# A change to a kernel

A Trainium2 kernel in raw Bass. Each change is traced through the code before it is run; then its result is given, and at the end why.

## The inputs

From the reference program:

~~~python
kernel_name = 'mk_gnn_preln_d2_gnn_r8_3df9b3'
~~~

The reference program's inputs, by name, type and shape:

~~~text
x: float32 [6250, 128]
src: int32 [106250]
dst: int32 [106250]
edge_attr_128: float32 [106250, 128]
L0_gnn_W_l1: float32 [128, 128]
L0_gnn_b_l1: float32 [128]
L0_gnn_W_r1: float32 [128, 128]
L0_gnn_W_l2: float32 [128, 128]
L0_gnn_b_l2: float32 [128]
L0_gnn_W_r2: float32 [128, 128]
L0_gnn_W_l3: float32 [128, 128]
L0_gnn_b_l3: float32 [128]
L0_gnn_W_r3: float32 [128, 128]
L1_gnn_mw1: float32 [256, 128]
L1_gnn_mb1: float32 [128]
L1_gnn_uw1: float32 [256, 128]
L1_gnn_ub1: float32 [128]
L1_gnn_uw2: float32 [128, 128]
L1_gnn_ub2: float32 [128]
~~~

## The kernel

This version passes the check below. Parts that the changes do not touch are left out, as marked.

~~~python
from contextlib import ExitStack
import concourse.bass as bass
from concourse import mybir
F32 = mybir.dt.float32
BF16 = mybir.dt.bfloat16
F16 = mybir.dt.float16
I32 = mybir.dt.int32
U32 = mybir.dt.uint32
ALU = mybir.AluOpType
ACT = mybir.ActivationFunctionType
AX_X = mybir.AxisListType.X
P = 128
N = 6250
D = 128
E = 106250
EPS = 1e-5
NTILE = -(-N // P)
NP = NTILE * P
JC = 4
CH = JC * P
NCH = -(-NTILE // JC)
JL = NTILE - (NCH - 1) * JC
BT = 3
W = 31
NT = -(-E // (P * BT)) * BT
NB = NT // BT
EP = NT * P
PAD_DST = 8191
HOTS = 6
SUM_BANKS = [2, 5, 5, 3]
NPRE = 4
AHEAD = 3
EDGE_BANKS = 4
NEF = 6
ADD_LAG = 3
HALF = 2 * BT
NHALF = -(-NT // HALF)
CW = 10
GT = 12
G = 100
RG = 5
NR = 9
R0 = 7
NG = NR * RG
NC = NG * GT
SPLIT = R0 * RG * GT
KW = NTILE * CW
KEYS = KW + NTILE
KS = KEYS + KEYS % 2
LB = 6
NPAIR = 6
NBANK = 4
FAR = 1.0e6
PIECE = [10, 10, 10, 10, 9]
NPIECE = len(PIECE)
RING = 2
DB = 2
DEGREE_AT = [12, 19, 26, 33, 40, 46]
ADD_AT = [2, 4, 6, 8, 10]
NA = NP + G
assert sum(PIECE) == NTILE and KW <= 512 and RG * G <= 512 and NC * P <= E and GT % BT == 0 and GT % LB == 0
assert len(DEGREE_AT) * DB == GT and len(ADD_AT) == RG and ADD_AT[-1] < DEGREE_AT[0] and PAD_DST >= NP + W
ROUNDS = [R0, NR, NR, 0]
ROUNDS_BEFORE = [sum(ROUNDS[:l]) for l in range(4)]
FIRST = [r * RG * GT // BT for r in ROUNDS]
BLOCKS = [NB - f for f in FIRST]
BLOCKS_BEFORE = [sum(BLOCKS[:l]) for l in range(5)]
STEPS = [r * NTILE for r in ROUNDS]
LEAD, STEP_NUM, STEP_DEN = 90, 7, 10
BLOCK_FROM, BLOCK_NUM, BLOCK_DEN, BLOCK_TAIL = 13, 4, 1, 4
def steps_done(l, i):
    if l > 0:
        return i + 1
    counting = max(0, min(i, NC - 1) - LEAD + 1) * STEP_NUM // STEP_DEN
    return min(STEPS[0], counting + max(0, i - NC + 1))
ROUNDS_COUNTING = -(-steps_done(0, NC - 1) // NTILE)
def block_tick(l, n):
    if l > 0:
        return (n + 2) * STEPS[l] // (BLOCKS[l] + 1) - 1
    i = BLOCK_FROM + n * BLOCK_NUM // BLOCK_DEN
    in_count = (NC - BLOCK_FROM) * BLOCK_DEN // BLOCK_NUM
    return i if n < in_count else NC + BLOCK_TAIL * (n - in_count + 1)
TICKS = [NC + STEPS[0] - steps_done(0, NC - 1), STEPS[1], STEPS[2], 0]
assert all(block_tick(l, BLOCKS[l] - 1) < TICKS[l] and steps_done(l, TICKS[l] - 1) == STEPS[l] for l in range(3))
def ticks(l):
    n = 0
    for i in range(TICKS[l]):
        n0 = n
        while n < BLOCKS[l] and block_tick(l, n) <= i:
            n += 1
        yield i, range(n0, n), range(steps_done(l, i - 1) if i else 0, steps_done(l, i))
EARLY = 3
LAPS = 7
def chunk_sem(c):
    return c if c < EARLY else EARLY + (c - EARLY) // 2
CHUNK_SEMS = chunk_sem(NCH - 1) + 1
OWN_FIRST, OWN_EVERY = 36, 15
OWN = list(range(OWN_FIRST, NB, OWN_EVERY))
POOLED = [n for n in range(NB) if n not in OWN]
SLAB = 7
NSLAB = NTILE // SLAB
SLABS = 3
assert NSLAB * SLAB == NTILE and 2 * NSLAB < OWN_EVERY and OWN_FIRST - OWN_EVERY - 5 >= NCH + 3
def slab_tick(k, i):
    return OWN[k] - OWN_EVERY + 2 * i
def slabs_at(at):
    return [(k, i) for k in range(len(OWN)) for i in range(NSLAB) if slab_tick(k, i) == at]
def pooled(n):
    return sum(1 for m in OWN if m < n) * -1 + n
def slot(l, n):
    g = BLOCKS_BEFORE[l] + n
    return g % LAPS, g // LAPS
def after(eng, sem, value):
    if value > 0:
        eng.wait_ge(sem, value)
def staggered(*stages):
    for at in range(NCH + max(lag for lag, _ in stages)):
        for lag, stage in stages:
            if 0 <= at - lag < NCH:
                c = at - lag
                stage(c, c % 2, JC if c < NCH - 1 else JL)
def gnn_kernel(nc, x, src_t, src_row, dst_t, dst_first, tile_first, edge_T, WlT, bl, WrT, mw1, mb1, uw1, ub1, uw2, ub2, out):
    with ExitStack() as ctx:
        def sb(name, shape, dt=F32):
            return ctx.enter_context(nc.sbuf_tensor(name, shape, dt))
        def sem(name):
            return ctx.enter_context(nc.semaphore(name))
        bank = [ctx.enter_context(nc.psum_tensor(f"bank{b}", [P, 512], F32)) for b in range(8)]
        table = [nc.dram_tensor(f"table{l}", [NP, D if l == 3 else 3 * D], F32 if l == 3 else BF16).ap() for l in range(4)]
        counts = nc.dram_tensor("counts", [NG, P, NTILE * G], F16).ap()
        ident = sb("ident", [P, P])
        ones_h = sb("ones_h", [P, P], BF16)
        iota_f = sb("iota_f", [P, P])
        iota_h = sb("iota_h", [P, KS], F16)
        wl = sb("wl", [P, 3, D])
        wr = sb("wr", [P, 3, D])
        mw = sb("mw", [P, 2, D])
        uw = sb("uw", [P, 2, D])
        uw2_sb = sb("uw2_sb", [P, D])
        bcol = sb("bcol", [P, 4])
        mb1_all = sb("mb1_all", [P, 1, D])
        ub2_all = sb("ub2_all", [P, 1, D])
# ... lines 143 to 157 left out
        acc = sb("acc", [P, 2, NA])
# ... lines 159 to 166 left out
        PIECES, PAIRS, LOWS, DEGS = RING * RG * PIECE[0] * G, NPAIR * KS, 2 * LB * P, DB * RG * G
# ... lines 168 to 172 left out
        EF, PRE = NEF * HALF * P, NPRE * BT * D
        efT = region[:, 0:2 * EF].bitcast(F32).rearrange("p (q n) -> p q n", q=NEF)
        pre = region[:, 2 * EF:2 * EF + 2 * PRE].bitcast(F32).rearrange("p (q n) -> p q n", q=NPRE)
        msg = region[:, 2 * EF + 2 * PRE:2 * EF + 4 * PRE].bitcast(F32).rearrange("p (q t d) -> p q t d", q=NPRE, t=BT)
        scratch = region[:, :].bitcast(I32)
        wides = [KS, NT, NT, NC, NC, NC + 2, NC, NC, NC, NC, NT, NT]
        iota_i, dst_i, first_i, src_high, src_low, start_i, own_i, carry_i, offset_i, valid_i, outside_i, real_i = (
            scratch[:, sum(wides[:n]):sum(wides[:n + 1])] for n in range(len(wides)))
        start_f, own, carry, offset, valid, outside, real = (
            a.bitcast(F32) for a in (start_i, own_i, carry_i, offset_i, valid_i, outside_i, real_i))
        rest_rows = gath[:, 0:2 * JC, :].rearrange("p (q j) d -> p q j d", q=2)
        dense_sum = sb("dense_sum", [P, RG * G])
        SHARED = 2 * NTILE * G
        shared = sb("shared", [P, SHARED], F16)
        stage = shared[:, :].rearrange("p (g h w) -> p g h w", g=2, h=NTILE)
        rows, z_rows, hn, xin = (shared[:, n * 2 * 2 * CH:(n + 1) * 2 * 2 * CH].bitcast(F32).rearrange("p (q j d) -> p q j d", q=2, j=JC)
                                 for n in range(4))
        z = z_rows.rearrange("p q j d -> p q (j d)")
        EB = BT * P
        slab = shared[:, 0:SLABS * SLAB * EB].bitcast(BF16).rearrange("p (q h e) -> p q h e", q=SLABS, h=SLAB)
        own_high = shared[:, 8192:8192 + EB]
        own_src = shared[:, 8192 + EB:8192 + 3 * EB].bitcast(I32)
        own_low_i, own_high_i, own_off = key[:, 0:EB].bitcast(I32), dense_sum[:, 0:EB].bitcast(I32), low[:, 0:EB]
        assert SLABS * SLAB * EB <= 8192 and 8192 + 3 * EB <= SHARED
        stats = sb("stats", [P, 2, JC, 6])
        meanvar = sb("meanvar", [P, 2, JC, 2])
# ... lines 199 to 211 left out
        PREP_PLACES, PREP_LEFT = 8, 40
# ... lines 213 to 231 left out
        dense_added = sem("dense_added")
        ef_in = [sem(f"ef_in{q}") for q in range(NEF)]
        edge_mm = sem("edge_mm")
        pre_ready = sem("pre_ready")
        msg_ready = sem("msg_ready")
        own_src_in = sem("own_src_in")
        own_step = sem("own_step")
        slab_ready = sem("slab_ready")
        slab_used = sem("slab_used")
        u_in = [sem(f"u_in{q}") for q in range(2)]
        acc_zeroed = sem("acc_zeroed")
        degree_zeroed = sem("degree_zeroed")
        out_written = [sem("out_written0"), sem("out_written1")]
        table_in = [[sem(f"table_in{l}_{q}") for q in range(2)] for l in range(4)]
        x_chunk_in = [sem(f"x_chunk_in{c}") for c in range(CHUNK_SEMS)]
        x_in = [sem("x_in0"), sem("x_in1")]
        LN = ["stats_ready", "var_ready", "std_ready", "rstd_ready", "y_ready", "hn_ready", "turned", "hT_ready"]
        CONV = ["agg_ready", "z_mm", "z_ready", "turned", "rows_ready", "res_ready"]
        PARTS = ["part0_ready", "part1_ready", "rest_ready", "parts_ready"]
        USED = [LN + PARTS, CONV + PARTS, CONV + PARTS, LN + ["agg_ready", "z_mm", "z_ready", "x1_ready", "hn_turned", "row_mm", "rows_ready", "h_added", "ub2_added"],
                ["z_mm", "z_ready", "row_mm", "rows_ready"]]
        USED[1] = USED[1] + ["sums_done", "degree_ready", "inverse_ready"]
        st = [{n: sem(f"n{k}_{n}") for n in names} for k, names in enumerate(USED)]
        LEFT = ["idx", "gathered", "onehot", "summed", "added"]
        lf = [{n: sem(f"left{l}_{n}") for n in LEFT + (["ef_in", "edge_mm", "pre", "msg"] if l == 3 else [])} for l in range(4)]
        def apart(eng):
            eng.sem_inc(passed, 1)
        def cols(c, n):
            return slice(c * CH, c * CH + n * P)
        def node_rows(t, c, n):
            return t[cols(c, n), :].rearrange("(j p) d -> p j d", p=P)
        def by_tile(b, n):
            return bank[b][:, 0:n * P].rearrange("p (j d) -> p j d", j=n)
        def kept(c, n):
            return acc[:, 1, cols(c, n)].rearrange("p (j d) -> p j d", j=n)
        def kept_rows(c, q, n):
            return kept(c, n)
        def hn_rows(c, q, n):
            return hn[:, q, 0:n]
        def parts_rows(c, q, n):
            return parts[:, c * JC:c * JC + n].rearrange("p j a d -> p j (a d)")
        def rows_rows(c, q, n):
            return rows[:, q, 0:n]
        def count_bank(t):
            return bank[2 + t % NBANK][:, 0:KW].rearrange("p (h w) -> p h w", h=NTILE)
        def sum_bank_of(ordinal):
            counting = ordinal < ROUNDS_COUNTING
            return 6 if counting else 6 - (ordinal - ROUNDS_COUNTING) % 2
        def sum_bank(ordinal):
            return bank[sum_bank_of(ordinal)][:, 0:RG * G]
        def summed_in(l, n):
            return bank[n % SUM_BANKS[l]]
        def edge_bank(n):
            return bank[7] if n in OWN else bank[SUM_BANKS[3] + pooled(n) % EDGE_BANKS]
        def piece_slot(l, r, p):
            x = NPIECE * (ROUNDS_BEFORE[l] + r) + p
            return x, x % RING
        block = ctx.enter_context(nc.Block())
        @block.sync
        def _(sp):
            def load_x_chunk(c):
                n = JC if c < NCH - 1 else JL
                sp.dma_start(kept(c, n), node_rows(x, c, n)).then_inc(x_chunk_in[chunk_sem(c)], 16)
            for c in range(EARLY):
                load_x_chunk(c)
            sp.dma_start(dst_i, dst_t).then_inc(edges_in, 16)
            sp.dma_start(first_i, tile_first.to_broadcast([P, NT])).then_inc(edges_in, 16)
            sp.dma_start(first_row[:, :], dst_first).then_inc(edges_in, 16)
            sp.dma_start(src_sb[:, :], src_t).then_inc(edges_in, 16)
            for c in range(EARLY, NCH):
                load_x_chunk(c)
            for to, of in [(wl[:, :, :], WlT), (wr[:, :, :], WrT), (mw[:, :, :], mw1.rearrange("(t k) m -> k t m", t=2)),
                           (uw[:, :, :], uw1.rearrange("(t k) m -> k t m", t=2)), (uw2_sb[:, :], uw2),
                           (mb1_all[:, 0, :], mb1.rearrange("(o d) -> o d", o=1).to_broadcast([P, D])),
                           (ub2_all[:, 0, :], ub2.rearrange("(o d) -> o d", o=1).to_broadcast([P, D]))]:
                sp.dma_start(to, of).then_inc(consts_in, 16)
            for k in range(4):
                b = ub1 if k == 3 else bl[k]
                sp.dma_start(bcol[:, k:k + 1], b.rearrange("(d o) -> d o", o=1)).then_inc(consts_in, 16)
            def write_table(l, s, ready, of):
                def stage(c, q, n):
                    sp.wait_ge(s[ready], c + 1)
                    sp.dma_start(node_rows(table[l], c, n), of(c, q, n)).then_inc(table_in[l][q], 16)
                return stage
            staggered((0, write_table(0, st[0], "parts_ready", parts_rows)))
            def load_piece(l, r, p):
                at, w = sum(PIECE[:p]), PIECE[p]
                x, q = piece_slot(l, r, p)
                after(sp, piece_used, x - RING + 1)
                sp.dma_start(ring[:, q, :, 0:w * G],
                             counts[bass.ds(RG * r, RG), :, at * G:(at + w) * G].rearrange("b p n -> p b n")
                             ).then_inc(counts_in[q], 16)
            def load_edges(h):
                w = min(HALF, NT - h * HALF) * P
                after(sp, edge_mm, 2 * (h - NEF + 1))
                sp.dma_start(efT[:, h % NEF, 0:w], edge_T[:, bass.ds(h * HALF * P, w)]).then_inc(ef_in[h % NEF], 16)
            for l in range(4):
# ... lines 329 to 340 left out
                else:
# ... lines 342 to 344 left out
                    for h in range(NEF, NHALF):
                        at = 2 * (h - NEF)
                        for c in range(at, min(at + 2, NCH)):
                            n = JC if c < NCH - 1 else JL
                            after(sp, st[2]["rest_ready"], NCH + c - 1 if c > 1 else 0)
                            sp.dma_start(xin[:, c % 2, 0:n], node_rows(table[3], c, n)).then_inc(u_in[c % 2], 16)
                        if own < len(OWN) and at >= slab_tick(own, 0) - 13:
                            after(sp, own_step, 3 * own - 2)
                            sp.dma_start(own_src, src_row[0:1, OWN[own] * EB:(OWN[own] + 1) * EB].to_broadcast([P, EB])).then_inc(own_src_in, 16)
                            own += 1
                        load_edges(h)
                    assert own == len(OWN)
                sp.wait_ge(flag_ready, 1)
                n_left = sp.value_load(left_flag[0:1, 0:1], min_val=0, max_val=EP)
                with sp.If(n_left > 0):
                    s = lf[l]
                    with sp.Fori(0, NT) as t:
                        sp.wait_ge(s["added"], NCH * t + 1)
                        apart(sp)
                        sp.dma_start(idx_left[:, :], src_t[:, bass.ds(t, 1)],
                                     allow_slow_non_contiguous=True).then_inc(s["idx"], 16)
                        if l == 3:
                            sp.dma_start(ef_left, edge_T[:, bass.ds(t * P, P)]).then_inc(s["ef_in"], 16)
                    sp.wait_ge(s["added"], NCH * NT + 1)
                if l < 2:
                    for p in range(RING):
                        load_piece(l + 1, 0, p)
                elif l == 2:
                    sp.wait_ge(piece_used, NPIECE * ROUNDS_BEFORE[3])
                    for h in range(NEF):
                        load_edges(h)
                if l < 2:
                    staggered((0, write_table(l + 1, st[l + 1], "parts_ready", parts_rows)))
                elif l == 2:
                    def load_x(c, q, n):
                        after(sp, st[3]["x1_ready"], c - 1)
                        sp.dma_start(xin[:, q, 0:n], node_rows(x, c, n)).then_inc(x_in[q], 16)
                    staggered((9, write_table(3, st[3], "rows_ready", rows_rows)), (0, load_x))
            def write_out(c, q, n):
                sp.wait_ge(st[4]["rows_ready"], c + 1)
                sp.dma_start(node_rows(out, c, n), rows[:, q, 0:n]).then_inc(out_written[q], 16)
            staggered((0, write_out))
            sp.wait_ge(out_written[0], 16 * -(-NCH // 2))
            sp.wait_ge(out_written[1], 16 * (NCH // 2))
        @block.gpsimd
        def _(pool):
# ... lines 391 to 397 left out
            nc.gpsimd.affine_select(out=ident[:, :], in_=ident[:, :], compare_op=ALU.not_equal, fill=1.0, base=0,
                                    pattern=[[-1, P]], channel_multiplier=1).then_inc(const_built, 1)
            def first_rest(s, of, to):
                def stage(c, q, n):
                    pool.wait_ge(s["part0_ready"], c + 1)
                    after(pool, s["parts_ready"], c - 1)
                    after(pool, s["part1_ready"], c - 1)
                    nc.gpsimd.tensor_tensor(to[:, q, 0:n], of(c, q, n), parts[:, c * JC:c * JC + n, 0, :], ALU.subtract).then_inc(s["rest_ready"], 1)
                return stage
            def third_part(s, of):
                def stage(c, q, n):
                    pool.wait_ge(s["part1_ready"], c + 1)
                    nc.gpsimd.tensor_tensor(parts[:, c * JC:c * JC + n, 2, :], of[:, q, 0:n], parts[:, c * JC:c * JC + n, 1, :],
                                            ALU.subtract).then_inc(s["parts_ready"], 1)
                return stage
            def zero(s):
                def stage(c, q, n):
                    pool.wait_ge(s["z_mm"], c + 1)
                    end = NA if c == NCH - 1 else (c + 1) * CH
                    nc.gpsimd.memset(acc[:, 0, c * CH:end], 0.0).then_inc(acc_zeroed, 1)
                return stage
            def add_h(c, q, n):
                pool.wait_ge(st[3]["hn_ready"], c + 1)
                nc.gpsimd.tensor_tensor(kept(c, n), kept(c, n), hn[:, q, 0:n], ALU.add).then_inc(st[3]["h_added"], 1)
            def add_ub2(c, q, n):
                pool.wait_ge(st[3]["h_added"], c + 1)
                nc.gpsimd.tensor_tensor(kept(c, n), kept(c, n), ub2_all[:, :, :].to_broadcast([P, n, D]), ALU.add).then_inc(st[3]["ub2_added"], 1)
            def at_least_one(c, q, n):
                if c == 0:
                    pool.wait_ge(st[1]["sums_done"], 1)
                to = acc[:, 1, cols(c, n)]
                nc.gpsimd.tensor_scalar(to, to, 1.0, None, ALU.max).then_inc(st[1]["degree_ready"], 1)
            pool.wait_ge(edges_in, 64)
            nc.gpsimd.memset(shared[:, :].bitcast(F32), 0.0).then_inc(starts_ready, 1)
            nc.gpsimd.memset(acc[:, 0, :], 0.0).then_inc(acc_zeroed, NCH)
            for l in range(4):
                if l == 0:
                    staggered((1, third_part(st[0], rest_rows)), (0, first_rest(st[0], kept_rows, rest_rows)))
                    pool.wait_ge(st[0]["parts_ready"], NCH)
                    pool.wait_ge(st[0]["turned"], NCH)
                    nc.gpsimd.memset(acc[:, 1, :], 0.0).then_inc(degree_zeroed, 1)
                elif l == 3:
                    staggered((5, add_ub2), (4, add_h), (0, zero(st[3])))
                elif l == 1:
                    staggered((11, third_part(st[1], hn)), (9, first_rest(st[1], rows_rows, hn)), (8, zero(st[1])), (0, at_least_one))
                else:
                    staggered((3, third_part(st[l], hn)), (0, zero(st[l])))
                pool.wait_ge(table_in[l][0], 16 * -(-NCH // 2))
                pool.wait_ge(table_in[l][1], 16 * (NCH // 2))
                for n in range(BLOCKS[l]):
                    if l == 3 and n in OWN:
                        continue
                    m = pooled(n) if l == 3 else n
                    place, _ = slot(l, m)
                    if l == 3:
                        after(pool, pre_ready, m - LAPS + 1)
                    else:
                        after(pool, block_summed, BLOCKS_BEFORE[l] + n - LAPS + 1)
                    apart(pool)
                    for j in range(BT):
                        t = BT * (FIRST[l] + n) + j
                        pool.indirect_dma_start(
                            out=(gath if l == 3 else gath_parts)[:, BT * place + j, :], out_offset=None, in_=table[l],
                            in_offset=bass.IndirectOffsetOnAxis(ap=src_sb[:, t:t + 1].bitcast(U32), axis=0),
                        ).then_inc(gathered[place], 16)
# ... lines 463 to 474 left out
        def _(act):
            act.wait_ge(const_built, 6)
            nc.scalar.copy(iota_h[:, :], iota_i).then_inc(prep_act, 1)
            def deviation(s):
                def stage(c, q, n):
                    act.wait_ge(s["var_ready"], c + 1)
                    nc.scalar.activation(std[:, q, 0:n], meanvar[:, q, 0:n, 1], ACT.Sqrt, bias=eps_col[:, 0:1]).then_inc(s["std_ready"], 1)
                return stage
            def positive(c, q, n):
                act.wait_ge(st[0]["y_ready"], c + 1)
                for j in range(n):
                    to = kept(c, n)[:, j, :]
                    m = nc.scalar.activation(to, to, ACT.Relu, scale=rstd[:, q, j:j + 1], bias=shift[:, q, j:j + 1])
                m.then_inc(st[0]["hn_ready"], 1)
            def features(s, turned, b):
                def stage(c, q, n):
                    act.wait_ge(s[turned], c + 1)
                    nc.scalar.copy(hT[:, cols(c, n)], bank[b + q][:, 0:n * P]).then_inc(s["hT_ready"], 1)
                return stage
            def second_part(s, of):
                def stage(c, q, n):
                    act.wait_ge(s["rest_ready"], c + 1)
                    nc.scalar.copy(parts[:, c * JC:c * JC + n, 1, :], of[:, q, 0:n]).then_inc(s["part1_ready"], 1)
                return stage
            def first_part(c, q, n):
                act.wait_ge(st[0]["hn_ready"], c + 1)
                nc.scalar.copy(parts[:, c * JC:c * JC + n, 0, :], kept(c, n)).then_inc(st[0]["part0_ready"], 1)
# ... lines 502 to 504 left out
            for l in range(4):
# ... lines 506 to 519 left out
                elif l == 3:
                    def u_first(c):
                        n = JC if c < NCH - 1 else JL
                        act.wait_ge(u_in[c % 2], 16 * (c // 2) + 16)
                        nc.scalar.copy(parts[:, c * JC:c * JC + n, 0, :], xin[:, c % 2, 0:n]).then_inc(st[2]["part0_ready"], 1)
                    def u_second(c):
                        n = JC if c < NCH - 1 else JL
                        act.wait_ge(st[2]["rest_ready"], NCH + c + 1)
                        nc.scalar.copy(parts[:, c * JC:c * JC + n, 1, :], z_rows[:, c % 2, 0:n]).then_inc(st[2]["part1_ready"], 1)
                    for n in range(NB):
# ... lines 530 to 534 left out
                        if n in OWN:
                            act.wait_ge(slab_used, NSLAB * (OWN.index(n) + 1))
                            of = bank[7][:, 0:BT * D]
                        else:
# ... lines 539 to 553 left out
                    def convolved(c, q, n):
                        act.wait_ge(s["z_mm"], c + 1)
                        to = hT[:, cols(c, n)] if l == 0 else z[:, q, 0:n * P]
                        if l == 1:
                            after(act, s["res_ready"], c - 1)
                        nc.scalar.activation(to, bank[q][:, 0:n * P], ACT.Relu, bias=bcol[:, l:l + 1]).then_inc(s["z_ready"], 1)
                    def by_rows(c, q, n):
                        act.wait_ge(s["turned"], c + 1)
                        after(act, s["rest_ready"], c - 1)
                        nc.scalar.copy(rows[:, q, 0:n], by_tile(2 + q, n)).then_inc(s["rows_ready"], 1)
                        nc.scalar.copy(parts[:, c * JC:c * JC + n, 0, :], by_tile(2 + q, n)).then_inc(s["part0_ready"], 1)
# ... lines 565 to 567 left out
                    def convolved(c, q, n):
                        act.wait_ge(s["z_mm"], c + 1)
                        after(act, s["turned"], c - 1)
                        nc.scalar.activation(z[:, q, 0:n * P], bank[q][:, 0:n * P], ACT.Identity, bias=bcol[:, 2:3]).then_inc(s["z_ready"], 1)
                    def normalised(c, q, n):
                        act.wait_ge(s["y_ready"], c + 1)
                        after(act, s["hn_turned"], c - 1)
                        after(act, s["h_added"], c - 1)
                        for j in range(n):
                            m = nc.scalar.activation(hn[:, q, j, :], kept(c, n)[:, j, :], ACT.Relu, scale=rstd[:, q, j:j + 1], bias=shift[:, q, j:j + 1])
                        m.then_inc(s["hn_ready"], 1)
                    staggered((7, features(s, "hn_turned", 4)), (5, normalised), (4, deviation(s)), (0, convolved))
            s = st[4]
            def updated(c, q, n):
                act.wait_ge(s["z_mm"], c + 1)
                after(act, s["row_mm"], c - 1)
                nc.scalar.activation(z[:, q, 0:n * P], bank[q][:, 0:n * P], ACT.Silu, bias=bcol[:, 3:4]).then_inc(s["z_ready"], 1)
            staggered((0, updated))
        @block.tensor
        def _(pe):
            pe.wait_ge(const_built, 6)
            def turn_rows(s, of, turned, b):
                def stage(c, q, n):
                    pe.wait_ge(s["hn_ready"], c + 1)
                    after(pe, s["hT_ready"], c - 1)
                    for j in range(n):
                        m = nc.tensor.transpose(bank[b + q][:, j * P:(j + 1) * P], of(c, q, n)[:, j, :], ident[:, :])
                    m.then_inc(s[turned], 1)
                return stage
            staggered((0, turn_rows(st[0], kept_rows, "turned", 2)))
            pe.wait_ge(st[0]["hT_ready"], NCH)
            pe.wait_ge(prep, PREP_LEFT)
            nc.tensor.matmul(bank[7][:, 0:1], ones, left_n[:, :], start=True, stop=True).then_inc(left_sum, 1)
            pe.wait_ge(consts_in, 16 * 11)
            pe.wait_ge(flag_ready, 1)
# ... lines 603 to 621 left out
            def low_of(t):
                return lowhot[:, t // LB % 2, t % LB, :]
            def count_tile(t):
                if t % LB == 0:
                    pe.wait_ge(lowhot_ready, t // LB + 1)
                pe.wait_ge(pairhot_ready, t + 1)
                after(pe, counts_ready, t - NBANK + 1)
                mm = nc.tensor.matmul(count_bank(t), low_of(t), pairhot[:, t % NPAIR, 0:KW].rearrange("p (h w) -> p h w", h=NTILE),
                                      start=True, stop=(t == 0))
                if t > 0:
                    mm = nc.tensor.matmul(count_bank(t)[:, :, 0:1], low_of(t - 1),
                                          pairhot[:, (t - 1) % NPAIR, KW:KEYS].rearrange("p (h o) -> p h o", o=1), start=False, stop=True)
                mm.then_inc(tile_counted, 1)
            def dense_step(l, d):
# ... lines 636 to 655 left out
                if l == 0 and hi in DEGREE_AT:
                    b = DEGREE_AT.index(hi)
                    pe.wait_ge(degree_hot_ready, len(DEGREE_AT) * r + b + 1)
                    if b == 0:
                        after(pe, dense_added, RG * r)
# ... lines 661 to 664 left out
            def edge_products(n):
                h = n // 2
                if n % 2 == 0:
                    pe.wait_ge(ef_in[h % NEF], 16 * (h // NEF) + 16)
                alone = n not in OWN
                if alone:
                    after(pe, pre_ready, pooled(n) - EDGE_BANKS + 1)
                for j in range(BT):
                    t = (n % 2) * BT + j
                    mm = nc.tensor.matmul(edge_bank(n)[:, j * D:(j + 1) * D], efT[:, h % NEF, t * P:(t + 1) * P],
                                          mw[:, 1, :], start=alone, stop=alone)
                mm.then_inc(edge_mm, 1)
# ... lines 677 to 689 left out
            for l in range(4):
# ... lines 691 to 713 left out
                with pe.If(n_left > 0):
                    s = lf[l]
                    with pe.Fori(0, NT) as t:
                        if l == 3:
                            pe.wait_ge(s["ef_in"], 16 * t + 16)
                            nc.tensor.matmul(bank[5][:, 0:D], ef_left, mw[:, 1, :], start=True, stop=True).then_inc(s["edge_mm"], 1)
                            pe.wait_ge(s["msg"], t + 1)
                        else:
# ... lines 722 to 738 left out
                def convolve(c, q, n):
                    pe.wait_ge(s["agg_ready"], c + 1)
                    after(pe, s["z_ready"], c - 1)
                    nc.tensor.matmul(bank[q][:, 0:n * P], wl[:, l, :], acc[:, 0, cols(c, n)], start=True, stop=False)
                    nc.tensor.matmul(bank[q][:, 0:n * P], wr[:, l, :], hT[:, cols(c, n)], start=False, stop=True).then_inc(s["z_mm"], 1)
                def turn_features(c, q, n):
                    pe.wait_ge(s["res_ready"] if l == 1 else s["z_ready"], c + 1)
                    after(pe, s["part0_ready"] if l < 2 else s["x1_ready"], c - 1)
                    for j in range(n):
                        of = z[:, q, j * P:(j + 1) * P] if l == 2 else hT[:, c * CH + j * P:c * CH + (j + 1) * P]
                        mm = nc.tensor.transpose(bank[2 + q][:, j * P:(j + 1) * P], of, ident[:, :])
                    mm.then_inc(s["turned"], 1)
                def message_rows(c, q, n):
                    pe.wait_ge(s["hT_ready"], c + 1)
                    after(pe, s["rows_ready"], c - 1)
                    for j in range(n):
                        to = bank[6 + q][:, j * P:(j + 1) * P]
                        mm = nc.tensor.matmul(to, hT[:, c * CH + j * P:c * CH + (j + 1) * P], mw[:, 0, :], start=True, stop=True)
                    mm.then_inc(s["row_mm"], 1)
# ... lines 758 to 764 left out
            def update(c, q, n):
                after(pe, s["z_ready"], c - 1)
                nc.tensor.matmul(bank[q][:, 0:n * P], uw[:, 0, :], hT[:, cols(c, n)], start=True, stop=False)
                nc.tensor.matmul(bank[q][:, 0:n * P], uw[:, 1, :], acc[:, 0, cols(c, n)], start=False, stop=True).then_inc(s["z_mm"], 1)
            def update_rows(c, q, n):
                pe.wait_ge(s["z_ready"], c + 1)
                after(pe, s["rows_ready"], c - 1)
                for j in range(n):
                    to = bank[2 + q][:, j * P:(j + 1) * P]
                    mm = nc.tensor.matmul(to, z[:, q, j * P:(j + 1) * P], uw2_sb[:, :], start=True, stop=True)
                mm.then_inc(s["row_mm"], 1)
            staggered((2, update_rows), (0, update))
        @block.vector
        def _(dve):
# ... lines 779 to 782 left out
                def stage(c, q, n):
                    before(c, q, n)
                    of = kept(c, n)
                    for j in range(n):
                        m = nc.vector.bn_stats(stats[:, q, j, :], of[:, j, :])
                    m.then_inc(s["stats_ready"], 1)
                    dve.wait_ge(s["stats_ready"], c + 1)
                    after(dve, s["std_ready"], c - 1)
                    for j in range(n):
                        m = nc.vector.bn_aggr(meanvar[:, q, j, :], stats[:, q, j, :])
                    m.then_inc(s["var_ready"], 1)
                return stage
            def normalise(c, q, n):
                s = st[0]
                dve.wait_ge(s["std_ready"], c + 1)
                after(dve, s["hn_ready"], c - 1)
                nc.vector.reciprocal(rstd[:, q, 0:n], std[:, q, 0:n]).then_inc(s["rstd_ready"], 1)
                dve.wait_ge(s["rstd_ready"], c + 1)
                nc.vector.scalar_tensor_tensor(out=shift[:, q, 0:n], in0=meanvar[:, q, 0:n, 0], scalar=-1.0, in1=rstd[:, q, 0:n],
                                               op0=ALU.mult, op1=ALU.mult).then_inc(s["y_ready"], 1)
            def x_loaded(c, q, n):
                k = chunk_sem(c)
                dve.wait_ge(x_chunk_in[k], 16 * sum(chunk_sem(o) == k for o in range(NCH)))
            def first_rest(s, of, to):
                def stage(c, q, n):
                    dve.wait_ge(s["part0_ready"], c + 1)
                    after(dve, s["parts_ready"], c - 1)
                    after(dve, s["part1_ready"], c - 1)
                    nc.vector.tensor_tensor(to[:, q, 0:n], of(c, q, n), parts[:, c * JC:c * JC + n, 0, :], ALU.subtract).then_inc(s["rest_ready"], 1)
                return stage
            steps = [0]
            def step(ins):
                steps[0] += 1
                ins.then_inc(prep, 1)
                dve.wait_ge(prep, steps[0])
            def prepare():
# ... lines 819 to 822 left out
                for t in range(1, GT):
                    here, before = by_group[:, :, t:t + 1], by_group[:, :, t - 1:t]
                    dve.wait_ge(starts_step, 2 * t - 1)
                    nc.vector.scalar_tensor_tensor(out=here, in0=before, scalar=float(CW), in1=here, op0=ALU.add, op1=ALU.min).then_inc(starts_step, 1)
                    dve.wait_ge(starts_step, 2 * t)
                    nc.vector.tensor_tensor(here, here, before, ALU.max).then_inc(starts_step, 1)
                    if t == GT // 2:
                        yield
# ... lines 831 to 896 left out
            def among(c, q, n):
                next(preparing, None)
# ... lines 899 to 907 left out
            for l in range(4):
                R = 2 if l == 0 else 1
                def hot(n):
                    after(dve, block_summed, BLOCKS_BEFORE[l] + n - HOTS + 1)
                    b = rel[:, bass.ds(FIRST[l] + n, 1), :].rearrange("p o t -> p t o").to_broadcast([P, BT, W])
                    nc.vector.tensor_tensor(onehot[:, n % HOTS], iota_w, b, ALU.is_equal).then_inc(onehot_ready, 1)
                def add(n):
                    if n == 0:
                        dve.wait_ge(acc_zeroed, NCH * (l + 1))
                    done = BLOCKS_BEFORE[l] + n
                    w0 = dve.value_load(first_row[0:1, bass.ds(FIRST[l] + n, 1)], min_val=0, max_val=N - 1)
                    dve.wait_ge(block_summed, done + 1)
                    after(dve, added, done)
                    to = acc[:, 0:R, bass.ds(w0, W)]
                    nc.vector.tensor_tensor(to, to, summed_in(l, n)[:, 0:R * W].rearrange("p (r w) -> p r w", r=R), ALU.add).then_inc(added, 1)
                def drain_round(r):
                    ordinal = ROUNDS_BEFORE[l] + r
                    dve.wait_ge(piece_used, NPIECE * (ordinal + 1))
                    after(dve, dense_added, RG * ordinal)
                    for b in range(RG):
                        m = nc.vector.scalar_tensor_tensor(out=dense_sum[:, b * G:(b + 1) * G], in0=iota_f[:, 0:G],
                                                           scalar=width[:, RG * r + b:RG * r + b + 1], in1=sum_bank(ordinal)[:, b * G:(b + 1) * G],
                                                           op0=ALU.is_lt, op1=ALU.mult)
                    m.then_inc(round_drained, 1)
                def add_group(r, b, summed):
# ... lines 933 to 939 left out
                    if l == 0:
                        dve.wait_ge(degree_hot_used, len(DEGREE_AT) * (r + 1))
                        to = acc[:, 1, bass.ds(w0, G)]
                        m = nc.vector.tensor_tensor(to, to, bank[7][:, b * G:(b + 1) * G], ALU.add)
                    m.then_inc(dense_added, 1)
                    dve.wait_ge(dense_added, ordinal + 1)
                def low_hot(b):
                    if b > 1:
                        dve.wait_ge(tile_counted, LB * (b - 1) + 1)
                    of = low[:, b * LB:(b + 1) * LB].rearrange("p (j o) -> p j o", o=1).to_broadcast([P, LB, P])
                    among = iota_h[:, 0:P].rearrange("p (o n) -> p o n", o=1).to_broadcast([P, LB, P])
                    nc.vector.tensor_tensor(lowhot[:, b % 2], among, of, ALU.is_equal).then_inc(lowhot_ready, 1)
                def pair_hot(t):
                    after(dve, tile_counted, t - NPAIR + 2)
                    nc.vector.tensor_scalar(pairhot[:, t % NPAIR, :], iota_h[:, :], key[:, t:t + 1], None, ALU.is_equal).then_inc(pairhot_ready, 1)
                def hot_degree(r, b):
                    after(dve, degree_hot_used, len(DEGREE_AT) * r + b)
                    among = iota_f[:, 0:G].rearrange("p (o n) -> p o n", o=1).to_broadcast([P, RG, G])
                    for j in range(DB):
                        of = group_rel[:, RG * r:RG * (r + 1), b * DB + j:b * DB + j + 1].to_broadcast([P, RG, G])
                        m = nc.vector.tensor_tensor(degree_hot[:, j], among, of, ALU.is_equal)
                    m.then_inc(degree_hot_ready, 1)
# ... lines 962 to 971 left out
                def u_rest(c):
                    n = JC if c < NCH - 1 else JL
                    dve.wait_ge(st[2]["part0_ready"], NCH + c + 1)
                    after(dve, st[2]["parts_ready"], NCH + c - 1 if c > 1 else 0)
                    nc.vector.tensor_tensor(z_rows[:, c % 2, 0:n], xin[:, c % 2, 0:n], parts[:, c * JC:c * JC + n, 0, :],
                                            ALU.subtract).then_inc(st[2]["rest_ready"], 1)
                def u_third(c):
                    n = JC if c < NCH - 1 else JL
                    dve.wait_ge(st[2]["part1_ready"], NCH + c + 1)
                    nc.vector.tensor_tensor(parts[:, c * JC:c * JC + n, 2, :], z_rows[:, c % 2, 0:n], parts[:, c * JC:c * JC + n, 1, :],
                                            ALU.subtract).then_inc(st[2]["parts_ready"], 1)
                def own_keys(k):
# ... lines 984 to 990 left out
                    nc.vector.tensor_scalar(own_low_i, own_src, P - 1, None, ALU.bitwise_and)
                    nc.vector.tensor_scalar(own_high_i, own_src, 7, None, ALU.arith_shift_right).then_inc(own_step, 1)
                    dve.wait_ge(own_step, 3 * k + 1)
                    nc.vector.tensor_scalar(own_off, own_low_i, p_col[:, 0:1], float(P), ALU.not_equal, ALU.mult).then_inc(own_step, 1)
                    dve.wait_ge(own_step, 3 * k + 2)
                    nc.vector.tensor_tensor(own_high, own_off, own_high_i, ALU.add).then_inc(own_step, 1)
                def own_hots(k, i, hs):
                    g = NSLAB * k + i
                    if i == 0:
                        dve.wait_ge(own_step, 3 * k + 3)
                    after(dve, slab_used, g - SLABS + 1)
                    for h in hs:
                        m = nc.vector.tensor_scalar(slab[:, g % SLABS, h, :], own_high, float(i * SLAB + h), None, ALU.is_equal)
                    if hs[-1] == SLAB - 1:
                        m.then_inc(slab_ready, 1)
                def add_features(n):
                    dve.wait_ge(edge_mm, n + 1)
                    m = pooled(n)
                    place, fills = slot(3, m)
                    dve.wait_ge(gathered[place], 16 * BT * (fills + 1))
                    after(dve, msg_ready, POOLED[m - NPRE] + 1 if m >= NPRE else 0)
                    nc.vector.tensor_tensor(pre[:, m % NPRE], edge_bank(n)[:, 0:BT * D],
                                            gath[:, BT * place:BT * (place + 1), :].rearrange("p t d -> p (t d)"), ALU.add).then_inc(pre_ready, 1)
# ... lines 1014 to 1065 left out
                with dve.If(n_left > 0):
                    s = lf[l]
                    nc.vector.memset(hot_left, 0.0).then_inc(s["added"], 1)
                    with dve.Fori(0, NT) as t:
# ... lines 1070 to 1073 left out
                        for c in range(NCH):
# ... lines 1075 to 1078 left out
                            dve.wait_ge(s["summed"], NCH * t + c + 1)
                            to = acc[:, 0, c * CH:c * CH + w]
                            m = nc.vector.tensor_tensor(to, to, bank[4][:, 0:w], ALU.add)
                            if l == 0:
                                to = acc[:, 1, c * CH:c * CH + w]
                                m = nc.vector.tensor_tensor(to, to, bank[5][:, 0:w], ALU.add)
                            m.then_inc(s["added"], 1)
                    dve.wait_ge(s["added"], NCH * NT + 1)
                if l == 3:
                    break
                if l == 0:
                    dve.sem_inc(st[1]["sums_done"], 1)
                s = st[l + 1]
                def inverse(c, q, n):
                    dve.wait_ge(s["degree_ready"], c + 1)
                    to = acc[:, 1, cols(c, n)]
                    nc.vector.reciprocal(to, to).then_inc(s["inverse_ready"], 1)
                def average(c, q, n):
                    if l == 0:
                        dve.wait_ge(s["inverse_ready"], c + 1)
                    to = acc[:, 0, cols(c, n)]
                    nc.vector.tensor_tensor(to, to, acc[:, 1, cols(c, n)], ALU.mult).then_inc(s["agg_ready"], 1)
                def add_input(c, q, n):
                    dve.wait_ge(s["z_ready"], c + 1)
                    to = hT[:, cols(c, n)]
                    nc.vector.tensor_tensor(to, z[:, q, 0:n * P], to, ALU.add).then_inc(s["res_ready"], 1)
                def residual(c, q, n):
                    dve.wait_ge(s["turned"], c + 1)
                    dve.wait_ge(x_in[q], 16 * (c // 2) + 16)
                    nc.vector.tensor_tensor(kept(c, n), xin[:, q, 0:n], by_tile(2 + q, n), ALU.add).then_inc(s["x1_ready"], 1)
                    dve.wait_ge(s["x1_ready"], c + 1)
                def scale_and_shift(c, q, n):
                    dve.wait_ge(s["std_ready"], c + 1)
                    after(dve, s["hn_ready"], c - 1)
                    nc.vector.reciprocal(rstd[:, q, 0:n], std[:, q, 0:n]).then_inc(s["rstd_ready"], 1)
                    dve.wait_ge(s["rstd_ready"], c + 1)
                    nc.vector.scalar_tensor_tensor(out=shift[:, q, 0:n], in0=meanvar[:, q, 0:n, 0], scalar=-1.0, in1=rstd[:, q, 0:n],
                                                   op0=ALU.mult, op1=ALU.mult).then_inc(s["y_ready"], 1)
                def with_bias(c, q, n):
                    dve.wait_ge(s["row_mm"], c + 1)
                    after(dve, table_in[3][q], 16 * (c // 2))
                    nc.vector.tensor_tensor(rows[:, q, 0:n], by_tile(6 + q, n), mb1_all[:, :, :].to_broadcast([P, n, D]),
                                            ALU.add).then_inc(s["rows_ready"], 1)
                if l == 0:
                    staggered((1, average), (0, inverse))
                elif l == 1:
                    staggered((5, first_rest(s, rows_rows, hn)), (3, add_input), (0, average))
                else:
                    staggered((12, with_bias), (8, scale_and_shift), (6, statistics(s, residual)), (0, average))
            s = st[4]
            def result(c, q, n):
                dve.wait_ge(s["row_mm"], c + 1)
                dve.wait_ge(st[3]["ub2_added"], c + 1)
                after(dve, out_written[q], 16 * (c // 2))
                nc.vector.tensor_tensor(rows[:, q, 0:n], by_tile(2 + q, n), kept(c, n), ALU.add).then_inc(s["rows_ready"], 1)
            staggered((0, result))
def kernel(**inputs):
    import numpy as np
# ... lines 1137 to 1160 left out
    args = [nc.dram_tensor(f"in_{n}", v.shape, mybir.dt.from_np(v.dtype), kind="ExternalInput").ap() for n, v in arrays.items()]
    out = nc.dram_tensor("out", (NP, D), F32, kind="ExternalOutput").ap()
# ... lines 1163 to 1166 left out
~~~

## The check

Each version is built for the chip and then run in the instruction-level simulator with its race detector on. The run must end, and the outputs must be finite and agree with the reference within bounds. A version can fail by a data race, a semaphore race, a deadlock, NaN or inf, wrong values, a read of memory that it has not written, or a refusal by the build. The simulator fills memory that was never written with NaN and refuses most reads of bytes that still belong to an earlier tile.

## Change 1, to the kernel above

~~~diff
--- before.py
+++ after.py
@@ -91,6 +91,9 @@
         yield i, range(n0, n), range(steps_done(l, i - 1) if i else 0, steps_done(l, i))
 EARLY = 3
 LAPS = 7
+DIRECT = 2
+SPREAD = [(2, 4), (4, 8), (8, 13)]
+assert SPREAD[0][0] == DIRECT and SPREAD[-1][1] == NCH
 def chunk_sem(c):
     return c if c < EARLY else EARLY + (c - EARLY) // 2
 CHUNK_SEMS = chunk_sem(NCH - 1) + 1
@@ -127,6 +130,8 @@
             return ctx.enter_context(nc.semaphore(name))
         bank = [ctx.enter_context(nc.psum_tensor(f"bank{b}", [P, 512], F32)) for b in range(8)]
         table = [nc.dram_tensor(f"table{l}", [NP, D if l == 3 else 3 * D], F32 if l == 3 else BF16).ap() for l in range(4)]
+        degree_row = nc.dram_tensor("degree_row", [1, NP], F32).ap()
+        inverse_row = nc.dram_tensor("inverse_row", [1, NP], F32).ap()
         counts = nc.dram_tensor("counts", [NG, P, NTILE * G], F16).ap()
         ident = sb("ident", [P, P])
         ones_h = sb("ones_h", [P, P], BF16)
@@ -182,6 +187,7 @@
             a.bitcast(F32) for a in (start_i, own_i, carry_i, offset_i, valid_i, outside_i, real_i))
         rest_rows = gath[:, 0:2 * JC, :].rearrange("p (q j) d -> p q j d", q=2)
         dense_sum = sb("dense_sum", [P, RG * G])
+        small = dense_sum[0:NTILE - DIRECT * JC, 0:P]
         SHARED = 2 * NTILE * G
         shared = sb("shared", [P, SHARED], F16)
         stage = shared[:, :].rearrange("p (g h w) -> p g h w", g=2, h=NTILE)
@@ -241,6 +247,8 @@
         u_in = [sem(f"u_in{q}") for q in range(2)]
         acc_zeroed = sem("acc_zeroed")
         degree_zeroed = sem("degree_zeroed")
+        degree_moved = sem("degree_moved")
+        inverse_in = [sem(f"inverse_in{k}") for k in range(len(SPREAD))]
         out_written = [sem("out_written0"), sem("out_written1")]
         table_in = [[sem(f"table_in{l}_{q}") for q in range(2)] for l in range(4)]
         x_chunk_in = [sem(f"x_chunk_in{c}") for c in range(CHUNK_SEMS)]
@@ -250,7 +258,7 @@
         PARTS = ["part0_ready", "part1_ready", "rest_ready", "parts_ready"]
         USED = [LN + PARTS, CONV + PARTS, CONV + PARTS, LN + ["agg_ready", "z_mm", "z_ready", "x1_ready", "hn_turned", "row_mm", "rows_ready", "h_added", "ub2_added"],
                 ["z_mm", "z_ready", "row_mm", "rows_ready"]]
-        USED[1] = USED[1] + ["sums_done", "degree_ready", "inverse_ready"]
+        USED[1] = USED[1] + ["sums_done", "degree_ready", "inverse_ready", "small_ready"]
         st = [{n: sem(f"n{k}_{n}") for n in names} for k, names in enumerate(USED)]
         LEFT = ["idx", "gathered", "onehot", "summed", "added"]
         lf = [{n: sem(f"left{l}_{n}") for n in LEFT + (["ef_in", "edge_mm", "pre", "msg"] if l == 3 else [])} for l in range(4)]
@@ -366,6 +374,18 @@
                         if l == 3:
                             sp.dma_start(ef_left, edge_T[:, bass.ds(t * P, P)]).then_inc(s["ef_in"], 16)
                     sp.wait_ge(s["added"], NCH * NT + 1)
+                if l == 0:
+                    by_tiles = "o (t p) -> (o t) p"
+                    sp.wait_ge(st[1]["sums_done"], 1)
+                    sp.dma_start(degree_row[0:1, DIRECT * CH:NP], acc[0:1, 1, DIRECT * CH:NP]).then_inc(degree_moved, 16)
+                    sp.wait_ge(degree_moved, 16)
+                    sp.dma_start(small, degree_row[0:1, DIRECT * CH:NP].rearrange(by_tiles, p=P)).then_inc(degree_moved, 16)
+                    sp.wait_ge(st[1]["small_ready"], 2)
+                    sp.dma_start(inverse_row[0:1, DIRECT * CH:NP].rearrange(by_tiles, p=P), small).then_inc(degree_moved, 16)
+                    sp.wait_ge(degree_moved, 48)
+                    for k, (c0, c1) in enumerate(SPREAD):
+                        of = slice(c0 * CH, min(c1 * CH, NP))
+                        sp.dma_start(acc[:, 1, of], inverse_row[0:1, of].to_broadcast([P, of.stop - of.start])).then_inc(inverse_in[k], 16)
                 if l < 2:
                     for p in range(RING):
                         load_piece(l + 1, 0, p)
@@ -439,7 +459,9 @@
                 elif l == 3:
                     staggered((5, add_ub2), (4, add_h), (0, zero(st[3])))
                 elif l == 1:
-                    staggered((11, third_part(st[1], hn)), (9, first_rest(st[1], rows_rows, hn)), (8, zero(st[1])), (0, at_least_one))
+                    for c in range(DIRECT):
+                        at_least_one(c, c % 2, JC)
+                    staggered((3, third_part(st[1], hn)), (0, zero(st[1])))
                 else:
                     staggered((3, third_part(st[l], hn)), (0, zero(st[l])))
                 pool.wait_ge(table_in[l][0], 16 * -(-NCH // 2))
@@ -1094,8 +1116,10 @@
                     to = acc[:, 1, cols(c, n)]
                     nc.vector.reciprocal(to, to).then_inc(s["inverse_ready"], 1)
                 def average(c, q, n):
-                    if l == 0:
+                    if l == 0 and c < DIRECT:
                         dve.wait_ge(s["inverse_ready"], c + 1)
+                    elif l == 0:
+                        dve.wait_ge(inverse_in[[c0 <= c < c1 for c0, c1 in SPREAD].index(True)], 16)
                     to = acc[:, 0, cols(c, n)]
                     nc.vector.tensor_tensor(to, to, acc[:, 1, cols(c, n)], ALU.mult).then_inc(s["agg_ready"], 1)
                 def add_input(c, q, n):
@@ -1119,8 +1143,21 @@
                     after(dve, table_in[3][q], 16 * (c // 2))
                     nc.vector.tensor_tensor(rows[:, q, 0:n], by_tile(6 + q, n), mb1_all[:, :, :].to_broadcast([P, n, D]),
                                             ALU.add).then_inc(s["rows_ready"], 1)
+                def small_inverse():
+                    dve.wait_ge(degree_moved, 32)
+                    nc.vector.tensor_scalar(small, small, 1.0, None, ALU.max).then_inc(s["small_ready"], 1)
+                    dve.wait_ge(s["small_ready"], 1)
+                    nc.vector.reciprocal(small, small).then_inc(s["small_ready"], 1)
+                def average_spread(c, q, n):
+                    if c >= DIRECT:
+                        average(c, q, n)
                 if l == 0:
-                    staggered((1, average), (0, inverse))
+                    for c in range(DIRECT):
+                        inverse(c, c % 2, JC)
+                        average(c, c % 2, JC)
+                        if c == 0:
+                            small_inverse()
+                    staggered((3, first_rest(s, rows_rows, hn)), (0, average_spread))
                 elif l == 1:
                     staggered((5, first_rest(s, rows_rows, hn)), (3, add_input), (0, average))
                 else:
~~~

### Trace

1. The diff, hunk by hunk.
   - Constants: `DIRECT = 2`, and `SPREAD` over chunks 2-4, 4-8 and 8-13, with an assertion.
   - Two DRAM rows, `degree_row` and `inverse_row`, each [1, NP] F32.
   - `small` is a view of `dense_sum`, partitions 0:NTILE-8, columns 0:128.
   - Semaphores `degree_moved`, three `inverse_in`, and `small_ready` in `st[1]`.
   - SP, l == 0: degrees go to DRAM, to `small`, back to DRAM, and are broadcast into `acc[:, 1]`.
   - Pool, l == 1: `at_least_one` only for chunks 0 and 1. `first_rest` is gone, `third_part` lags 3 and `zero` lags 0.
   - `average`: waits `inverse_ready` for c < 2, otherwise one of `inverse_in`.
   - DVE, l == 0: `small_inverse`, two direct chunks, then `first_rest` at lag 3 with `average_spread` at lag 0.

2. Shapes. NTILE = 49, NP = 6272, CH = 512, NCH = 13 and JL = 1. `DIRECT * CH` = 1024, leaving 5248 = 41 * 128 columns. `small` has 49 - 8 = 41 partitions by 128, inside `dense_sum` [128, 500]. The view `"o (t p) -> (o t) p"` gives [41, 128]. The merged o has size 1, so it adds no address, though its stride (6272) is not 41 * 128. Nothing printed says the builder objects to that, so no verdict rests on it. Spread slices are 1024:2048, 2048:4096 and 4096:min(6656, 6272) = 6272. The assertion holds: 2 == 2 and 13 == 13.

3. Is partition 0 alone enough as a source of degrees? The later `average` multiplies features on partitions by `acc[:, 1, cols]` along the free dimension, and the old path computed `max` and reciprocal elementwise on every partition. The degree of a node is therefore the same number on all partitions if its sum came from an all-ones stationary operand. `ones_h` is [P, P] BF16, which fits. The matmul lines are partly left out (`sum_block`, `dense_step`). The printed shape of `average` needs equal rows anyway, because column n must hold 1/degree of node n on each feature partition. Reading row 0 is right.

4. Who wrote `acc[0:1, 1, 1024:6272]` before the first DMA? DVE did, through `add`, `add_group` and the leftover loop. SP waits `sp.wait_ge(st[1]["sums_done"], 1)`, and DVE issues `dve.sem_inc(st[1]["sums_done"], 1)` after its sums. A sequencer increment alone does not show completion. The leftover branch ends with `dve.wait_ge(s["added"], NCH * NT + 1)` and `add_group` ends with a `dense_added` wait. The final wait on `added` after the last `add` would lie in lines 1014 to 1065, left out. The same signal released Pool's rewrite of these same columns, so SP demands nothing stronger of it.

5. Chain of `degree_moved`. DMA 1 brings 16 and SP waits 16. DMA 2 is issued and brings 32, and DVE waits 32. DMA 3 is issued only after `small_ready` >= 2 and brings 48, and SP waits 48. One DMA on this semaphore is in flight at any moment, so the Trainium skill's (DMA: Bandwidth & Descriptors) warning about two DMAs sharing a semaphore does not apply. Each wait is for a full multiple of 16, the only value that shows all data landed. The DRAM read of `degree_row` follows a completed write; so does the read of `inverse_row`. Only columns 1024 and up are read, exactly those written.

6. `small_ready`: `tensor_scalar` brings 1, DVE waits 1, `reciprocal` brings 2, SP waits 2. The same-engine read-after-write in place is guarded. Both operands are SBUF F32 starting at partition 0.

7. Does `small` overwrite live `dense_sum`? Its writer is `drain_round` and its reader is `add_group`, both on DVE in layer 0, the latter closed by `dve.wait_ge(dense_added, ordinal + 1)` before `sums_done`. The next writer is DVE's `drain_round` in layer 1. DMA 3 reads `small`, and DVE first passes `inverse_in`, whose DMAs SP issues after `degree_moved` 48. That orders the read before the overwrite.

8. The broadcast writes `acc[:, 1, 1024:6272]`. Earlier accesses: DMA 1's read, complete at 16, and DVE sums, ordered by `sums_done`. Pool's `at_least_one` touches 0:1024 only. `zero` touches `acc[:, 0]` only. DVE's `average(2)` picks index 0, `average(4)` index 1, `average(8)` and `average(12)` index 2, each waiting 16 on a semaphore with exactly one DMA. In layers 1 and 2 `average` waits for nothing here, yet DVE has already passed all three. The source row repeated 128 times is a broadcast source, as in `src_row[0:1, ...].to_broadcast`.

9. Counts. `degree_ready` reaches 2, with `inverse(0)` and `inverse(1)` waiting 1 and 2. `inverse_ready` reaches 2, waited 1 and 2. `agg_ready` receives 2 + 11 = 13 in chunk order, so `convolve(12)` waiting 13 is met. The removed waits are those for c >= 2 on both sides, removed consistently.

10. Start-up cycle? DVE does `inverse(0)`, `average(0)`, then waits `degree_moved` 32. SP needs `sums_done`, already given, and nothing else. DVE gives `small_ready` 2, then does chunk 1. SP sends the broadcasts before it blocks in `write_table(1)`. `load_piece(1, 0, p)` comes after them. Pool needs only `sums_done` for chunks 0 and 1. No cycle.

11. `first_rest` on DVE, st[1]. It writes `hn[:, q]`, which Pool's `third_part` and ACT's `second_part` read. For chunk c it waits `parts_ready` and `part1_ready` at c - 1, thus chunk c - 2 in the same q is finished. It reads `rows` and `parts[..., 0, :]`, both ACT writes: `part0_ready` follows the copy into `rows`, and ACT is strict FIFO. Is that enough for the rows copy? Pool waited on the same `part0_ready` before, and layer 1 on DVE uses this very function. In `st[1]`, `rest_ready` has one incrementer, 13 in all.

12. Can `first_rest(c)` at lag 3 block an `average` that its own input needs? At iteration c + 3 DVE has issued averages through c + 2. Path: `by_rows(c)` on ACT, `turn_features(c)` on PE, `convolved(c)`, `convolve(c)`, the last needing `agg_ready` c + 1 directly. PE and ACT issue in their own stagger, however: if a stage lags k, `turn_features(c)` comes after `convolve(c + k - 1)`, which is satisfied for k <= 3. The PE and ACT stagger calls for l < 2 are in lines 758 to 764 and 565 to 567, left out. Layer 1's DVE at lag 5 with `add_input` at 3 limits those lags to about 5 if shared. No printed line makes lag 3 insufficient, so this stays a risk and not a finding.

13. Pool at lag 3: `third_part(c)` comes after `zero(c + 2)`, needing `z_mm` c + 3, hence `average(c + 2)`. `first_rest(c + 2)` needs `parts_ready` c + 1, and DVE reaches it at iteration c + 5 with averages through c + 4 issued. Middle trip c = 4: `zero(6)` needs `average(6)`; DVE blocks at `first_rest(6)` in iteration 9, having issued `average(8)`. Last trips: after at = 12 no `zero` remains, and `third_part(12)` waits `part1_ready` 13. It drains.

14. The `shared` bytes of `hn` (halves 4096-6143) overlap `stage`. The `counts` writes from `stage` are in omitted lines. DVE now also inherits SP's order through `degree_moved`, and it follows the ACT and PE chain that Pool followed. No printed line shows an open overlap.

15. Weighing. Semaphores grow by 5. The riskiest new access is the broadcast DMA into `acc[:, 1, 1024:]`, closed by `sp.wait_ge(degree_moved, 48)` before it and `dve.wait_ge(inverse_in[...], 16)` after it. The residual danger is a hang from unseen lags in step 12, ahead of a refusal of the size-1 merge. The forecast is a pass.

Verdict before the run: it passes the check (chance of passing: 78 in 100).

### Result

The version passed the check. It also gave the right result on a Trainium2 chip.

## Why change 1 passed

A near version failed with a data race:

~~~text
RaceCondition: Single-core race (core 0)
WRITE(acc) without proper synchronization with prior op READ(acc) that updates degree_moved to 16, but this WRITE only waited on degree_moved >= 0. The prior op is SDMA packets on HWDGE queue of SP (qSPDynamicHW) engines 0 (#76 on engine 0).
Prior Instruction I-222 :  SP DMACopy wait:S[n1_sums_done]>=1 out=[dt.float32@degree_row_set:[[6272, 1], [1, 6272]]] in=[dt.float32@acc_set+6372:[[12744, 1], [1, 6272]]] queue=qSPDynamicHW mode=Copy oob_is_err=True cce_op=AluOpType.bypass single_packet=False ant_dge_precooked=True  update:S[degree_moved]+=16
[cut]
~~~

From that version to this one:

~~~diff
--- before.py
+++ after.py
@@ -188,5 +188,5 @@
         rest_rows = gath[:, 0:2 * JC, :].rearrange("p (q j) d -> p q j d", q=2)
         dense_sum = sb("dense_sum", [P, RG * G])
-        small = dense_sum[0:NTILE, 0:P]
+        small = dense_sum[0:NTILE - DIRECT * JC, 0:P]
         SHARED = 2 * NTILE * G
         shared = sb("shared", [P, SHARED], F16)
@@ -378,9 +378,9 @@
                     by_tiles = "o (t p) -> (o t) p"
                     sp.wait_ge(st[1]["sums_done"], 1)
-                    sp.dma_start(degree_row, acc[0:1, 1, 0:NP]).then_inc(degree_moved, 16)
+                    sp.dma_start(degree_row[0:1, DIRECT * CH:NP], acc[0:1, 1, DIRECT * CH:NP]).then_inc(degree_moved, 16)
                     sp.wait_ge(degree_moved, 16)
-                    sp.dma_start(small, degree_row.rearrange(by_tiles, p=P)).then_inc(degree_moved, 16)
+                    sp.dma_start(small, degree_row[0:1, DIRECT * CH:NP].rearrange(by_tiles, p=P)).then_inc(degree_moved, 16)
                     sp.wait_ge(st[1]["small_ready"], 2)
-                    sp.dma_start(inverse_row.rearrange(by_tiles, p=P), small).then_inc(degree_moved, 16)
+                    sp.dma_start(inverse_row[0:1, DIRECT * CH:NP].rearrange(by_tiles, p=P), small).then_inc(degree_moved, 16)
                     sp.wait_ge(degree_moved, 48)
                     for k, (c0, c1) in enumerate(SPREAD):
~~~

After `sums_done` reaches 1, two parties touch plane 1 of `acc` at once. SP's first DMA reads row 0. Pool's `at_least_one` and DVE's `inverse` rewrite chunks 0 and 1 in place, columns 0 to 1023.

Nothing orders Pool's writes, or DVE's `inverse(0)`, after that DMA. Pool never waits on `degree_moved`, and DVE first waits on it inside `small_inverse`, after `inverse(0)` is issued. Only disjoint bytes keep this right: `acc[0:1, 1, DIRECT * CH:NP]` begins at column 1024.

The near version read `acc[0:1, 1, 0:NP]`. Its message shows source offset 6372 (= NA, the start of plane 1) and 6272 elements, and a WRITE(acc) that waited only for `degree_moved >= 0`. The writing instruction is cut off. Likely it is Pool's `tensor_scalar` on chunk 0. The broadcasts do not fit, since SP waits for 48 before them.

The rule comes from the message: a write to bytes that a DMA reads must be ordered after that read, and a wait for the DMA's full completion count does this. The Trainium skill's DMA page likewise says that only the full 16 means the transfer has finished. For columns 1024 and up the rule is met by SP's waits for 16 and 48, then by DVE's waits of 16 on `inverse_in`.

The trace in hindsight. The forecast was right. Step 5 noted that only columns 1024 and up are read, and step 8 that `at_least_one` touches 0:1024. Together they hold the deciding fact, but step 8 tested it against the broadcast. No step set DMA 1's read against Pool's `tensor_scalar` or DVE's `inverse(0)`, and step 15 named the broadcast as the riskiest access instead. The pass settles step 2's doubt about the size-1 merge and, for this build, step 12's about lag 3. Steps 3, 4, 12 and 14 leaned on left-out lines, and step 11 closed the rows copy partly on layer 1 using the same function.

To carry over. When a DMA takes over part of a buffer whose other part is still rewritten in place by engines released by the same semaphore, compare the DMA's exact column range with each of those writes, because without a wait or a drain that orders them only disjoint bytes keep them apart.
